# A change to a kernel

A Trainium2 kernel in raw Bass. Each change is traced through the code before it is run; then its result is given, and at the end why.

## The inputs

From the reference program:

~~~python
kernel_name = 'mk_gnn_preln_d2_gnn_r8_f19c20'
~~~

The reference program's inputs, by name, type and shape:

~~~text
x: float32 [6250, 128]
src: int32 [206250]
dst: int32 [206250]
edge_attr_64: float32 [206250, 64]
L0_gnn_W1: float32 [128, 128]
L0_gnn_b1: float32 [128]
L0_gnn_W2: float32 [128, 128]
L0_gnn_b2: float32 [128]
L1_gnn_u: float32 [64, 64]
L1_gnn_w1: float32 [256, 256]
L1_gnn_b1: float32 [256]
L1_gnn_w2: float32 [256, 256]
L1_gnn_b2: float32 [256]
L1_gnn_w3: float32 [256, 128]
L1_gnn_b3: float32 [128]
~~~

## The kernel

This version passes the check below. Parts that the changes do not touch are left out, as marked.

~~~python
from contextlib import ExitStack
import concourse.bass as bass
from concourse import mybir
ALU = mybir.AluOpType
ACT = mybir.ActivationFunctionType
AX = mybir.AxisListType
F32 = mybir.dt.float32
F16 = mybir.dt.float16
I32 = mybir.dt.int32
I16 = mybir.dt.int16
P = 128
N, F = 6250, 128
E = 206250
HI = -(-N // P)
NP = HI * P
TAIL = N - (HI - 1) * P
PN = 2
MV = PN * HI
WP = 4
WN = WP * PN
NW = NP // WN
GW = 8
UW = 4
UP = UW * WP
GU = GW // UW
GN = GW * WN
NG = NW // GW
BG = 7
NB = NG // BG
BN = BG * GN
HG = HI // BG
BP = BN // PN
TP = BP // 2
FETCHES = 2 * NB
AC = 10
AE = P * AC
AT = -(-E // AE)
OVER = AT * AE - E
AH = AT // 2
AW = 44
AQ = 3
AU = 6
AS = 3
AK = 512 // AH
TURNS = AT // (AQ * AU)
TA, TB_, TC_, TC = 2, 3, 7, 7
RB = 4
CR = 3
GB = 5
SPLIT = [(k, min(GB, HI - k)) for k in range(0, HI, GB)]
EF = 64
HOT = AQ * AC * AW + EF - AW
EC = E // P
ET = E - P * EC
EDGES = ((P, slice(0, EC)), (ET, slice(EC, EC + 1)))
PADC = 2
EP = E + P * PADC
SB = 7
SR = 150
NSR = E // SR
FAR = 1e6
CLIP = 1000
SC1 = 4096.0
TOP = 16384.0
EPS = 1e-5
ROUNDS = -(-E // P) + 1
AROUNDS = -(-NP // AW)
assert OVER % AC == 0 and 0 < OVER < AE and TURNS * AQ * AU == AT and TC == TURNS - 2 and AU % AS == 0
def build(nc, x, src, dst, attr, W1, b1, W2, b2, u, w1, c1, w2, c2, w3, c3, out):
    with ExitStack() as top:
        def sb(name, shape, dt, ctx=top):
            return ctx.enter_context(nc.sbuf_tensor(name, shape, dt))
        def ps(name, shape, ctx):
            return ctx.enter_context(nc.psum_tensor(name, shape, F32))
        def sem(name, ctx=top):
            return ctx.enter_context(nc.semaphore(name))
        def scratch(name, shape, dt):
            return nc.dram_tensor(name, shape, dt, kind="Internal").ap()
# ... lines 79 to 99 left out
            def __init__(self, eng, s):
                self.eng, self.s, self.n = eng, s, 0
            def step(self, ins):
                self.n += 1
                ins.then_inc(self.s, 1)
            def wait(self):
                self.eng.wait_ge(self.s, self.n)
            def link(self, ins):
                self.step(ins)
                self.wait()
            def reuse(self, k, depth):
                if k >= depth:
                    self.eng.wait_ge(self.s, self.n - depth + 1)
# ... lines 113 to 121 left out
        def gate(eng, s, value):
            eng.wait_ge(s, value)
            eng.sem_inc(s_gate, 1)
        def inverse_root(ch, y, root, d, t):
            ch.link(nc.vector.reciprocal(y, root))
            ch.link(nc.vector.tensor_tensor(t, y, y, ALU.mult))
            ch.link(nc.vector.tensor_tensor(t, t, d, ALU.mult))
            ch.link(nc.vector.tensor_scalar(t, t, -0.5, 1.5, ALU.mult, ALU.add))
            ch.link(nc.vector.tensor_tensor(y, y, t, ALU.mult))
        def fetch_codes(pool, start, start_i, ql, indices, fetched, r, i, h):
            nc.gpsimd.tensor_copy(start_i[:, h, :], start[:, bass.ds(i * 4 + 2 * h, 2)]).then_inc(indices, 1)
            gate(pool, indices, r * NB + i * 2 + (h + 1))
            for k in range(2):
                nc.gpsimd.indirect_dma_start(
                    out=ql[:, h, k, :, :].rearrange("p s t -> p (s t)"), out_offset=None, in_=ql_d,
                    in_offset=bass.IndirectOffsetOnAxis(ap=start_i[:, h, k:k + 1], axis=0)).then_inc(fetched[h], 16)
        def subtract_codes(pool, ql, fetched, relative, r, i, h):
            gate(pool, fetched[h], r * (NB // 2 * 32) + i * 32 + 32)
            nc.gpsimd.tensor_tensor(
                ql[:, h, :, :, 0], ql[:, h, :, :, 0],
                pcode[:, bass.ds(i * 4 + 2 * h, 2)].unsqueeze(2).to_broadcast([TP, 2, P]), ALU.subtract
            ).then_inc(relative, 1)
            gate(pool, relative, (r * NB + i * 2 + h) * 2 + 1)
            nc.gpsimd.tensor_scalar(ql[:, h, :, :, 0], ql[:, h, :, :, 0], float(CLIP), None, ALU.min
                                    ).then_inc(relative, 1)
        TB = 4
        NT = 4
        CW = NT * P
        BATCH = [(k, min(TB, HI - k)) for k in range(0, HI, TB)]
        def load_nodes(sp, tile, s):
            sp.dma_start(tile[:, 0:HI - 1, :], x[0:(HI - 1) * P, :].rearrange("(c p) f -> p c f", p=P)).then_inc(s, 16)
            sp.dma_start(tile[0:TAIL, HI - 1, :], x[(HI - 1) * P:N, :]).then_inc(s, 16)
# ... lines 154 to 168 left out
        with ExitStack() as ph:
            rows = sb("rows", [P, RB * SB, SR], I32, ph)
            cmp = sb("cmp", [P, CR, NSR], F16, ph)
            again = sb("again", [P, CR, SR], F16, ph)
# ... lines 173 to 196 left out
            mean_var = sb("mean_var1", [P, HI, 2], F32, ph)
            var, root, tmp, rstd, shift, deg, droot, dtmp, sdis = (sb(f"{n}_x", [P, HI], F32, ph) for n in (
                "var", "root", "tmp", "rstd", "shift", "deg", "droot", "dtmp", "sdis"))
            hT = sb("hT", [P, 2, TB * P], F32, ph)
            square = sb("square", [P, F], F32, ph)
# ... lines 202 to 239 left out
            s_rows_i = sem("s_rows_i", ph)
            s_rows = [sem(f"s_rows{b}", ph) for b in range(HI // SB)]
            s_recounted = sem("s_recounted", ph)
            s_first = sem("s_first", ph)
            s_small_p = sem("s_small_p", ph)
            s_var = sem("s_var", ph)
            s_next = sem("s_next", ph)
            s_firstT = sem("s_firstT", ph)
            s_first_d = sem("s_first_d", ph)
            s_startT = sem("s_startT", ph)
            s_root = sem("s_root", ph)
            s_mxT = sem("s_mxT", ph)
            s_dis = sem("s_dis", ph)
# ... lines 253 to 264 left out
            s_loaded = [sem(f"s_loaded{k}", ph) for k in range(AU)]
            s_hot = sem("s_hot", ph)
            s_summed = sem("s_summed", ph)
            s_turn = sem("s_turn", ph)
# ... lines 269 to 276 left out
            s_hi = sem("s_hi1", ph)
            s_lo = sem("s_lo1", ph)
            AFILL = [(t, c, min(AK, AC - c)) for t in range(2) for c in range(0, AC, AK)]
            def attr_rounds(eng):
                eng.wait_ge(s_rounds, 1)
                return eng.value_load(rounds_i[0:1, 1:2], min_val=1, max_val=AROUNDS)
            def first_turn(eng, r):
                return eng.value_load(from_i[0:1, bass.ds(r, 1)], min_val=0, max_val=TURNS - 1)
            block = ph.enter_context(nc.Block())
            @block.sync
            def _(sp):
                with nc.allow_non_contiguous_dma(reason="one element of each row or tile, once"):
                    sp.dma_start(adst[0:AH - 1, 1, :], dst[AE - OVER:E - AE].rearrange("(q e) -> q e", e=2 * AE)[:, 0:AE]
                                 ).then_inc(s_adst, 16)
                    sp.dma_start(adst[1:AH, 0, :], dst[2 * AE - OVER:E].rearrange("(q e) -> q e", e=2 * AE)[:, 0:AE]
                                 ).then_inc(s_adst, 16)
                    sp.dma_start(adst[0:1, 0, :], dst[0:AE].rearrange("(q e) -> q e", q=1)).then_inc(s_adst, 16)
                    sp.dma_start(adst[AH - 1:AH, 1, :], dst[E - AE:E].rearrange("(q e) -> q e", q=1)).then_inc(s_adst, 16)
                    sp.dma_start(heads_i[:, :], dst.rearrange("(a r c) -> a r c", a=1, c=SR)[:, :, 0]
                                 ).then_inc(s_heads, 16)
                    sp.dma_start(base_i[:, 1:AT], dst[AE - OVER:E].rearrange("(a t e) -> a t e", a=1, e=AE)[:, :, 0]
                                 ).then_inc(s_base, 16)
                    sp.dma_start(base_i[:, 0:1], dst[0:1].rearrange("(a e) -> a e", a=1)).then_inc(s_base, 16)
                sp.wait_ge(s_const, 7)
                def load_unit(r, i, k):
                    n = (r * TURNS + i) * AU + k
                    if k == 0:
                        at = sp.value_load(at_i[0:1, bass.ds(i, 1)], min_val=0, max_val=E - AE)
                    gate(sp, s_summed, n + 1)
                    for q, m in ((0, 1), (1, AQ - 1)) if k == 0 else ((0, AQ),):
                        first = at if k == 0 and q == 0 else i * (AU * AQ * AE) + ((k * AQ + q) * AE - OVER)
                        sp.dma_start(arows[:, k, q:q + m, :, :].rearrange("p q c f -> p q (c f)"),
                                     attr[bass.ds(first, m * AE), :].rearrange("(q p c) f -> p q (c f)", q=m, p=P)
                                     ).then_inc(s_loaded[k], 16)
                with sp.Fori(0, TURNS - 1) as i:
                    for k in range(AU):
                        load_unit(0, i, k)
                rounds = attr_rounds(sp)
                with sp.Fori(0, rounds) as r:
                    start = first_turn(sp, r)
                    with sp.Fori(start, TURNS) as i:
                        for k in range(AU):
                            load_unit(r, i, k)
                sp.wait_ge(s_stored, 48)
                sp.wait_ge(s_first_d, 32)
                sp.wait_ge(s_w, 32)
            @block.gpsimd
            def _(pool):
                nc.gpsimd.iota(rel[:, :], [[1, P]], base=0, channel_multiplier=-1,
                               allow_small_or_imprecise_dtypes=True).then_inc(s_iota, 1)
                nc.gpsimd.memset(ones[:, :], 1.0).then_inc(s_iota, 1)
                nc.gpsimd.iota(tgt[:, :], [[P, HI]], base=0, channel_multiplier=1,
                               allow_small_or_imprecise_dtypes=True).then_inc(s_targets, 1)
                nc.gpsimd.memset(hot[:, :, :], 0.0).then_inc(s_const, 1)
                nc.gpsimd.iota(at_i[:, :], [[AU * AQ * AE, TURNS]], base=-OVER, channel_multiplier=0,
                               allow_small_or_imprecise_dtypes=True).then_inc(s_const, 1)
                nc.gpsimd.iota(iota_w[:, :], [[1, AW]], base=0, channel_multiplier=0,
                               allow_small_or_imprecise_dtypes=True).then_inc(s_const, 1)
                nc.gpsimd.iota(cap[:, :], [[AW, AROUNDS]], base=0, channel_multiplier=0,
                               allow_small_or_imprecise_dtypes=True).then_inc(s_const, 1)
                nc.gpsimd.memset(agg[:, :], 0.0).then_inc(s_const, 1)
                pool.wait_ge(s_const, 5)
                nc.gpsimd.memset(at_i[:, 0:1], 0).then_inc(s_const, 1)
                nc.gpsimd.memset(from_i[:, 1:AROUNDS], 0).then_inc(s_const, 1)
                nc.gpsimd.memset(from_i[:, 0:1], TURNS - 1).then_inc(s_const, 1)
                nc.gpsimd.memset(cnt[:, HI:HI + 1], float(E)).then_inc(s_targets, 1)
                nc.gpsimd.memset(half[:, :], NSR / 2.0 - 1.0).then_inc(s_targets, 1)
                nc.gpsimd.memset(qlpad[:, 0:PADC * 2:2], FAR).then_inc(s_pads, 1)
                nc.gpsimd.memset(qlpad[:, 1:PADC * 2:2], 0.0).then_inc(s_pads, 1)
                nc.gpsimd.iota(iota_mv[:, :], [[1, HI], [HI, PN]], base=0, channel_multiplier=0,
                               allow_small_or_imprecise_dtypes=True)
                nc.gpsimd.iota(iota_lo[:, :], [[1, P]], base=0, channel_multiplier=0,
                               allow_small_or_imprecise_dtypes=True)
                nc.gpsimd.iota(pcode[:, :], [[MV * TP, FETCHES]], base=0, channel_multiplier=MV,
                               allow_small_or_imprecise_dtypes=True)
                for k in range(HI):
                    if k % SB == 0:
                        pool.wait_ge(s_rows_i, k // SB + 1)
                    if k % SB == 0 and k >= RB * SB:
                        pool.wait_ge(s_recounted, k - (RB - 1) * SB)
                    nc.gpsimd.indirect_dma_start(
                        out=rows[:, k % (RB * SB), :], out_offset=None, in_=dst.rearrange("(r c) -> r c", c=SR),
                        in_offset=bass.IndirectOffsetOnAxis(ap=row_i[:, k:k + 1], axis=0)).then_inc(s_rows[k // SB], 16)
                pool.wait_ge(s_dis, 1)
                nc.gpsimd.tensor_scalar(sdis[:, :], dis[:, :], SC1, 0.0, ALU.mult, ALU.add).then_inc(s_sdis, 1)
                pool.wait_ge(s_firstT, 1)
                pool.dma_start(first_d.rearrange("(p c) -> p c", p=HI), firstT[:, :]).then_inc(s_first_d, 16)
                pool.wait_ge(s_first_d, 16)
                pool.dma_start(startT[:, :], first_d.rearrange("(k p) -> k p", k=FETCHES)).then_inc(s_startT, 16)
                pool.wait_ge(s_disT, 1)
                pool.dma_start(dis_d.rearrange("(p c) -> p c", p=HI), disT[:, :]).then_inc(s_first_d, 16)
                for q, (k, n) in enumerate(SPLIT):
                    pool.wait_ge(s_hi, q + 1)
                    nc.gpsimd.tensor_tensor(g_lo[:, k:k + n, :], scaled[:, q % 2, 0:n, :], g_hi[:, k:k + n, :],
                                            ALU.subtract).then_inc(s_lo, 1)
                pool.wait_ge(s_bound, 3)
                nc.gpsimd.partition_all_reduce(bound[:, :], bound[:, :], P, bass.bass_isa.ReduceOp.max
                                               ).then_inc(s_bound, 1)
                pool.wait_ge(s_pstart, 1)
                nc.gpsimd.tensor_copy(start_1[:, :], pstart[:, :]).then_inc(s_start1, 1)
                pool.wait_ge(s_start1, 1)
                pool.wait_ge(s_stored, 48)
                for h in range(2):
                    fetch_codes(pool, start_1, start_i1, ql_1, indices1, fetched1, 0, 0, h)
                    subtract_codes(pool, ql_1, fetched1, relative1, 0, 0, h)
            @block.vector
            def _(dve):
                ch = Chain(dve, s_dve)
                def make_hot(r, i, k):
                    n = (r * TURNS + i) * AU + k
                    dve.wait_ge(s_summed, n + 4)
                    nc.vector.tensor_tensor(
                        hot[:, k % AS, 0:AQ * AC * AW].rearrange("p (e n) -> p e n", n=AW),
                        iota_w[:, :].unsqueeze(1).to_broadcast([P, AQ * AC, AW]),
                        relT[:, bass.ds((i * AU + k) * AQ, AQ), :].rearrange("p q c -> p (q c)")
                        .unsqueeze(2).to_broadcast([P, AQ * AC, AW]), ALU.is_equal).then_inc(s_hot, 1)
                def add_unit(r, i, k):
                    n = (r * TURNS + i) * AU + k
                    at = [dve.value_load(base_i[0:1, bass.ds((i * AU + k) * AQ + q, 1)], min_val=0, max_val=NP)
                          for q in range(AQ)]
                    dve.wait_ge(s_summed, n + (AU + 1))
                    for q in range(AQ):
                        dve.wait_ge(s_moved, n * AQ + (q + AS * AQ))
                        nc.vector.tensor_tensor(agg[:, bass.ds(at[q], AW)], agg[:, bass.ds(at[q], AW)],
                                                agg_p[0:EF, k % AS, q * EF:q * EF + AW], ALU.add).then_inc(s_moved, 1)
                def unit(i, k):
                    if k + 2 < AU:
                        make_hot(0, i, k + 2)
                    else:
                        make_hot(0, i + 1, k + 2 - AU)
                    add_unit(0, i, k)
                nc.vector.memset(h[:, HI - 1, :], 0.0).then_inc(s_pad, 1)
                dve.sem_inc(s_moved, AS * AQ)
                dve.wait_ge(s_iota, 1)
                nc.vector.tensor_scalar(below[:, :], rel[:, :], -1.0, None, ALU.is_equal)
                nc.vector.tensor_scalar(corner[:, :], rel[:, :], float(P - 1), None, ALU.is_equal)
                nc.vector.tensor_scalar(ident[:, :], rel[:, :], 0.0, None, ALU.is_equal).then_inc(s_iota, 1)
                ch.step(nc.vector.memset(inv[:, :], 1.0 / SC1))
                dve.wait_ge(s_heads, 16)
                nc.vector.tensor_copy(heads[:, :], heads_i[:, :]).then_inc(s_heads_f, 1)
                dve.wait_ge(s_adst, 64)
                dve.wait_ge(s_const, 8)
                ch.link(nc.vector.tensor_copy(base_q[:, :], adst[:, :, 0]))
                for t in range(2):
                    nc.vector.tensor_scalar(arel[:, t, :], adst[:, t, :], base_q[:, t:t + 1], None, ALU.subtract
                                            ).then_inc(s_arel, 1)
                dve.wait_ge(s_heads_p, -(-NSR // 512))
                nc.vector.tensor_copy(heads_b[:, :], heads_p[:, 0:NSR]).then_inc(s_heads_b, 1)
                dve.wait_ge(s_targets, 3)
                nc.vector.tensor_scalar(tgt[:, :], tgt[:, :], -0.5, None, ALU.add).then_inc(s_heads_b, 1)
                dve.wait_ge(s_small_p, 2)
                dve.wait_ge(s_const, 8)
                ch.link(nc.vector.tensor_reduce(mx[:, 1:2], last_p[:, :], AX.X, ALU.max))
                ch.link(nc.vector.tensor_scalar(cap[:, :], cap[:, :], mx[:, 1:2], None, ALU.is_le,
                                                ALU.add, accum_out=rnd[:, :]))
                nc.vector.tensor_copy(rounds_i[:, 1:2], rnd[:, :]).then_inc(s_rounds, 1)
                dve.wait_ge(s_akept, len(AFILL))
                ch.link(nc.vector.memset(relT[0:OVER // AC, 1, :], FAR))
                dve.wait_ge(s_base, 32)
                make_hot(0, 0, 0)
                make_hot(0, 0, 1)
# ... lines 438 to 441 left out
                for m in range((TURNS - 1 - TA) * AU - 2):
                    unit(TA + m // AU, m % AU)
                    if m < HI // SB:
                        for k in range(m * SB, (m + 1) * SB):
                            ch.step(nc.vector.bn_stats(stats[:, k, :], h[:, k, :]))
                    elif m == 7:
# ... lines 448 to 450 left out
                        ch.wait()
                        nc.vector.tensor_scalar(var[:, :], mean_var[:, :, 1], EPS, None, ALU.add).then_inc(s_var, 1)
                    elif m == 14:
                        dve.wait_ge(s_root, 1)
                        inverse_root(ch, rstd[:, :], root[:, :], var[:, :], tmp[:, :])
                        nc.vector.scalar_tensor_tensor(out=shift[:, :], in0=mean_var[:, :, 0], scalar=-1.0,
                                                       in1=rstd[:, :], op0=ALU.mult, op1=ALU.mult).then_inc(s_shift, 1)
# ... lines 458 to 477 left out
                    elif m == 19:
# ... lines 479 to 481 left out
                        ch.link(nc.vector.tensor_tensor(deg[:, :], next_sb[:, :], cnt[:, 0:HI], ALU.subtract))
                        nc.vector.tensor_scalar(deg[:, :], deg[:, :], 1.0, 1.0, ALU.add, ALU.max).then_inc(s_var, 1)
                    elif m == 20:
                        dve.wait_ge(s_var, 2)
                        dve.wait_ge(s_root, 2)
                        inverse_root(ch, dis[:, :], droot[:, :], deg[:, :], dtmp[:, :])
                        dve.sem_inc(s_dis, 1)
# ... lines 489 to 510 left out
                        nc.vector.tensor_copy(pstart[:, :], start_p[:, :]).then_inc(s_pstart, 1)
                    elif m == 28:
                        dve.wait_ge(s_norm, 1)
                        ch_b = Chain(dve, s_bound)
                        ch_b.link(nc.vector.tensor_scalar(bound[:, :], b1_sb[:, :], -1.0, None, ALU.mult))
                        ch_b.link(nc.vector.tensor_tensor(bound[:, :], bound[:, :], b1_sb[:, :], ALU.max))
                        ch_b.link(nc.vector.scalar_tensor_tensor(out=bound[:, :], in0=norm[:, :], scalar=float(F) ** 0.5,
                                                                 in1=bound[:, :], op0=ALU.mult, op1=ALU.add))
                add_unit(0, TC, AU - 2)
                add_unit(0, TC, AU - 1)
                rounds = attr_rounds(dve)
                with dve.Fori(0, rounds) as r:
                    start = first_turn(dve, r)
                    with dve.Fori(start, TURNS) as i:
                        make_hot(r, i, 0)
                        make_hot(r, i, 1)
                        for k in range(AU):
                            if k + 2 < AU:
                                make_hot(r, i, k + 2)
                            add_unit(r, i, k)
                    nc.vector.tensor_scalar(iota_w[:, :], iota_w[:, :], float(AW), None, ALU.add).then_inc(s_turn, 1)
                    nc.vector.tensor_scalar(base_i[:, :], base_i[:, :], AW, NP, ALU.add, ALU.min).then_inc(s_turn, 1)
                    gate(dve, s_turn, r * 2 + 2)
                dve.wait_ge(s_bound, 4)
                ch_b = Chain(dve, s_bound)
                ch_b.n = 4
                ch_b.link(nc.vector.tensor_scalar(inv2[:, :], bound[:, :], 1.0 / TOP, 1e-30, ALU.mult, ALU.max))
                nc.vector.reciprocal(scale2[:, :], inv2[:, :])
            @block.scalar
            def _(act):
                def load_nodes_part(a, b):
                    act.dma_start(h[:, a:b, :], x[a * P:b * P, :].rearrange("(c p) f -> p c f", p=P)).then_inc(s_x, 16)
                def count_rows(b):
                    for k in range(b * SB, (b + 1) * SB):
                        if k >= CR:
                            act.wait_ge(s_counted, k - CR + 1)
                        nc.scalar.activation(cmp[:, k % CR, :], heads_b[:, :], ACT.Sign, bias=tgt[:, k:k + 1], scale=-1.0,
                                             accum_out=sign[:, k:k + 1]).then_inc(s_counted, 1)
                    act.wait_ge(s_counted, (b + 1) * SB)
                    ks = slice(b * SB, (b + 1) * SB)
                    nc.scalar.activation(row_i[:, ks], sign[:, ks], ACT.Relu, bias=half[:, :], scale=0.5
                                         ).then_inc(s_rows_i, 1)
                    nc.scalar.activation(cnt[:, ks], sign[:, ks], ACT.Relu, bias=half[:, :], scale=0.5
                                         ).then_inc(s_row_f, 1)
                def recount_rows(b):
                    act.wait_ge(s_rows[b], 16 * SB)
                    for k in range(b * SB, (b + 1) * SB):
                        if k >= CR:
                            act.wait_ge(s_recounted, k - CR + 1)
                        nc.scalar.activation(again[:, k % CR, :], rows[:, k % (RB * SB), :], ACT.Sign,
                                             bias=tgt[:, k:k + 1], scale=-1.0, accum_out=sign2[:, k:k + 1]
                                             ).then_inc(s_recounted, 1)
                act.wait_ge(s_adst, 64)
                act.wait_ge(s_heads, 16)
                act.wait_ge(s_pad, 1)
                act.dma_start(W1_sb[:, :], W1).then_inc(s_w, 16)
                with nc.allow_non_contiguous_dma(reason="a bias, one element per partition"):
                    act.dma_start(b1_sb[:, :], b1.rearrange("(p a) -> p a", a=1)).then_inc(s_w, 16)
                for f, (t, c, n) in enumerate(AFILL):
                    act.wait_ge(s_aturned, f + 1)
                    nc.scalar.copy(relT[:, t:AT:2, c:c + n].rearrange("p q c -> p c q"),
                                   tp[:, f % 2, 0:n * AH].rearrange("p (c q) -> p c q", q=AH)
                                   ).then_inc(s_akept, 1)
                act.wait_ge(s_heads_b, 2)
                for b in range(HI // SB):
                    count_rows(b)
                    if b < 4:
                        load_nodes_part(b * 12, b * 12 + 12)
                    if b == 3:
                        act.dma_start(h[0:TAIL, HI - 1, :], x[(HI - 1) * P:N, :]).then_inc(s_x, 16)
                        act.wait_ge(s_arel, 2)
                        act.wait_ge(s_heads_p, -(-NSR // 512))
                        for to, of in ((dst_i, dst), (src_i, src)):
                            act.dma_start(to[:, 0:EC], of[0:P * EC].rearrange("(p c) -> p c", p=P)).then_inc(s_edges, 16)
                            with nc.allow_non_contiguous_dma(reason="the last edges, one per partition"):
                                act.dma_start(to[0:ET, EC:EC + 1], of[P * EC:E].rearrange("(p c) -> p c", c=1)
                                              ).then_inc(s_edges, 16)
                    if b >= 2:
                        recount_rows(b - 2)
                for b in range(HI // SB - 2, HI // SB):
                    recount_rows(b)
                act.wait_ge(s_var, 1)
                nc.scalar.activation(root[:, :], var[:, :], ACT.Sqrt).then_inc(s_root, 1)
                act.wait_ge(s_shift, 1)
                def keep(i):
                    k, n = BATCH[i]
                    act.wait_ge(s_turned, i + 1)
                    if i >= 2:
                        act.wait_ge(s_hT[i % 2], 16 * (i // 2))
                    nc.scalar.copy(hT[:, i % 2, 0:n * P], tp[:, i % 2, 0:n * P]).then_inc(s_kept, 1)
                    act.wait_ge(s_kept, i + 1)
                    act.dma_start(hT_d[:, k * P:(k + n) * P], hT[:, i % 2, 0:n * P]).then_inc(s_hT[i % 2], 16)
                for i, (k, n) in enumerate(BATCH):
                    for c in range(k, k + n):
                        ins = nc.scalar.activation(h[:, c, :], h[:, c, :], ACT.Relu, bias=shift[:, c:c + 1],
                                                   scale=rstd[:, c:c + 1])
                    ins.then_inc(s_h, 1)
                    if i >= 1:
                        keep(i - 1)
                    if i == 4:
                        act.wait_ge(s_var, 2)
                        nc.scalar.activation(droot[:, :], deg[:, :], ACT.Sqrt).then_inc(s_root, 1)
                    if i == 2:
                        act.wait_ge(s_pads, 2)
                        act.wait_ge(s_codes, 2)
                        act.dma_start(ql_d[0:P * EC, :].rearrange("(p c) t -> p (c t)", p=P),
                                      ql[:, 0:EC, :].rearrange("p c t -> p (c t)")).then_inc(s_stored, 16)
                        with nc.allow_non_contiguous_dma(reason="the last edges, one per partition"):
                            act.dma_start(ql_d[P * EC:E, :].rearrange("(p c) t -> p (c t)", c=1),
                                          ql[0:ET, EC, :]).then_inc(s_stored, 16)
                        act.dma_start(ql_d[E:EP, :].rearrange("(p c) t -> p (c t)", p=P), qlpad[:, :]
                                      ).then_inc(s_stored, 16)
                keep(len(BATCH) - 1)
                def scale(q):
                    k, n = SPLIT[q]
                    if q >= 2:
                        act.wait_ge(s_lo, q - 1)
                    for c in range(n):
                        ins = nc.scalar.activation(scaled[:, q % 2, c, :], h[:, k + c, :], ACT.Identity,
                                                   scale=sdis[:, k + c:k + c + 1])
                    ins.then_inc(s_scaled, 1)
                    act.wait_ge(s_scaled, q + 1)
                    nc.scalar.copy(g_hi[:, k:k + n, :], scaled[:, q % 2, 0:n, :]).then_inc(s_hi, 1)
                act.wait_ge(s_norm_p, 1)
                nc.scalar.activation(norm[:, :], norm_p[:, :], ACT.Sqrt).then_inc(s_norm, 1)
                act.wait_ge(s_stored, 48)
                act.wait_ge(s_sdis, 1)
                for q in range(len(SPLIT)):
                    scale(q)
                for q in range(2):
                    act.wait_ge(s_hT[q], 16 * len(BATCH[q::2]))
            @block.tensor
            def _(pe):
                pe.sem_inc(s_summed, AU)
                def sum_unit(r, i, k):
                    n = (r * TURNS + i) * AU + k
                    gate(pe, s_loaded[k], (r * TURNS + i + 1) * (32 if k == 0 else 16))
                    gate(pe, s_hot, n + 1)
                    gate(pe, s_moved, n * AQ + AQ)
                    for q in range(AQ):
                        for c in range(AC):
                            e = (q * AC + c) * AW
                            ins = nc.tensor.matmul(agg_p[0:EF, k % AS, q * EF:(q + 1) * EF], arows[:, k, q, c, :],
                                                   hot[:, k % AS, e:e + EF], start=(c == 0), stop=(c == AC - 1))
                    ins.then_inc(s_summed, 1)
                def sum_turns(a, b):
                    with pe.Fori(a, b) as i:
                        for k in range(AU):
                            sum_unit(0, i, k)
                def turn_nodes(i):
                    k, n = BATCH[i]
                    pe.wait_ge(s_h, i + 1)
                    if i >= 2:
                        pe.wait_ge(s_kept, i - 1)
                    for c in range(n):
                        ins = nc.tensor.transpose(tp[:, i % 2, c * P:(c + 1) * P], h[:, k + c, :], ident[:, :])
                    ins.then_inc(s_turned, 1)
                pe.wait_ge(s_iota, 3)
                pe.wait_ge(s_heads_f, 1)
                for a in range(0, NSR, 512):
                    part = slice(a, min(a + 512, NSR))
                    nc.tensor.matmul(heads_p[:, part], ones[:, :], heads[:, part], start=True, stop=True
                                     ).then_inc(s_heads_p, 1)
# ... lines 674 to 721 left out
        def load_rounds(eng):
            return eng.value_load(rounds_i[0:1, 0:1], min_val=1, max_val=ROUNDS)
# ... lines 724 to 748 left out
                def fetch(r, i, h):
                    gate(pool, turned, r * NB + i * 2 + (h + 1))
                    fetch_codes(pool, start, start_i, ql, indices, fetched, r, i, h)
                def subtract(r, i, h):
                    subtract_codes(pool, ql, fetched, relative, r, i, h)
                def next_round(r):
                    nc.gpsimd.tensor_scalar(start[:, :], start[:, :], float(P), float(E), ALU.add, ALU.min
                                            ).then_inc(s_start, 1)
                    gate(pool, s_start, r + 2)
                def build_first(pool, rounds):
                    nc.gpsimd.memset(total[:, :], 0.0).then_inc(zeroed, 1)
                    with pool.Fori(0, rounds) as r:
                        with pool.Fori(0, NB // 2 - 1) as i:
                            for h in range(2):
                                fetch(r, i + 1, h)
                                subtract(r, i + 1, h)
                        next_round(r)
                        for h in range(2):
                            fetch(r + 1, 0, h)
                            subtract(r + 1, 0, h)
# ... lines 769 to 800 left out
                def add_block(r, b):
                    dve.wait_ge(dense_done, r * NB + b + 2)
                    nc.vector.tensor_tensor(
                        total[:, bass.ds(b * BN, BN)], total[:, bass.ds(b * BN, BN)],
                        dense_p[:, bass.ds(b % 2, 1), 0:BN].rearrange("p b n -> p (b n)"), ALU.add
                    ).then_inc(taken, 1)
# ... lines 807 to 823 left out
                def take_codes(r, b):
                    gate(act, turned, r * NB + b + 3)
                    gate(act, hot_ready, (r * NB + b) * (BG * GU) + 1)
                    nc.scalar.copy(
                        code[:, bass.ds(b % 2, 1), :, :, :].rearrange("p a t w d -> p (a t w) d"),
                        code_p[:, :, :, :].rearrange("p t k w -> p (t k w)").unsqueeze(2)
                        .to_broadcast([P, 2 * BP, 2])).then_inc(codes_ready, 1)
# ... lines 831 to 860 left out
                def turn_codes(r, b, h):
                    gate(pe, relative, r * (2 * NB) + b * 2 + 2)
                    gate(pe, codes_ready, r * NB + b + 1)
                    for k in range(2):
                        for t in range(2):
                            ins = nc.tensor.transpose(code_p[:, t, k, :],
                                                        ql[:, h, k, :, t], ident[0:TP, 0:TP])
                    ins.then_inc(turned, 1)
                def build_window(r, i, odd, k):
                    n = r * NW + i * GW + (k + 1)
                    if k % UW == 0:
                        pe.wait_ge(hot_ready, (r * NG + i) * GU + (k // UW + 1 + 2 * BG * GU))
                    pe.wait_ge(evicted, n)
                    for c in range(WP):
                        pair = k % UW * WP + c
                        ins = nc.tensor.matmul(win_p[:, k % 4, 0:WP * MV]
                                               .rearrange("p (h c t) -> p h c t", c=WP, t=PN)[:, :, c, :],
                                               st[:, odd, k // UW, pair, :], mv[:, odd, k // UW, pair, :],
                                               start=True, stop=True)
                    ins.then_inc(built, 1)
                def open_block(r, b):
                    gate(pe, evicted, r * NW + b * (BG * GW) + (BG * GW + 4))
                    gate(pe, taken, r * NB + b + 1)
                def multiply(half, j, k):
                    c = j * HG + k
                    for g in (g_hi, g_lo):
                        ins = nc.tensor.matmul(dense_p[:, half, 0:BN], g[:, c, :], adj[:, half, c, :],
                                               start=(c == 0 and g is g_hi), stop=(c == HI - 1 and g is g_lo))
                    if c == HI - 1:
                        ins.then_inc(dense_done, 1)
# ... lines 891 to 894 left out
                    def build_and_multiply(r, b, half):
                        for j in range(BG):
                            for k in range(GW):
                                build_window(r, b * BG + j, (1 - half + j) % 2, k)
                                if j == 0 and k == GW - HG:
                                    open_block(r, b - 1)
                                if k >= GW - HG:
                                    multiply(half, j, k - (GW - HG))
# ... lines 903 to 924 left out
                def _(pool):
                    on_pool(pool, load_rounds(pool))
                @block.vector
                def _(dve):
                    on_dve(dve, load_rounds(dve))
                @block.scalar
                def _(act):
                    on_act(act, load_rounds(act))
                @block.tensor
                def _(pe):
                    on_pe(pe, load_rounds(pe))
        def first_layer_end(total, s_out):
            with ExitStack() as ph:
# ... lines 938 to 955 left out
                    def store(i):
                        k, n = BATCH[i]
                        cols = slice(k * P, (k + n) * P)
                        sp.wait_ge(s_hn, i + 1)
                        sp.dma_start(h1T_d[:, cols], hn[:, cols]).then_inc(s_out, 16)
# ... lines 961 to 973 left out
                def _(pool):
                    for i, (k, n) in enumerate(BATCH):
                        c, d = cur[:, i % 4, 0:n * P], disb[:, i % 4, 0:n * P]
                        pool.wait_ge(s_cur[i % 4], 32 * (i // 4 + 1))
                        nc.gpsimd.tensor_tensor(c, c, d, ALU.mult).then_inc(s_own, 1)
                @block.vector
                def _(dve):
                    ch = Chain(dve, s_dve)
                    ch.link(nc.vector.tensor_scalar(sdis[:, :], dis[:, :], scale2[:, 0:1], None, ALU.mult))
                    def mix(i):
                        k, n = BATCH[i]
                        cols = slice(k * P, (k + n) * P)
                        c, d = cur[:, i % 4, 0:n * P], disb[:, i % 4, 0:n * P]
                        dve.wait_ge(s_own, i + 1)
                        ch.link(nc.vector.scalar_tensor_tensor(out=total[:, cols], in0=total[:, cols],
                                                               scalar=inv[:, 0:1], in1=c,
                                                               op0=ALU.mult, op1=ALU.add))
                        nc.vector.tensor_tensor(total[:, cols], total[:, cols], d, ALU.mult).then_inc(s_mixed, 1)
                    def low(i):
                        k, n = BATCH[i]
                        dve.wait_ge(s_hi, i + 1)
                        for c in range(n):
                            ins = nc.vector.scalar_tensor_tensor(
                                out=g_lo[:, k + c, :], in0=tp[:, i % 4, c, :], scalar=sdis[:, k + c:k + c + 1],
                                in1=g_hi[:, k + c, :], op0=ALU.mult, op1=ALU.subtract)
                        ins.then_inc(s_lo, 1)
                    LATE = 3
# ... lines 1001 to 1007 left out
                    def high(i):
                        k, n = BATCH[i]
                        act.wait_ge(s_turned, i + 1)
                        for c in range(n):
                            ins = nc.scalar.activation(g_hi[:, k + c, :], tp[:, i % 4, c, :], ACT.Identity,
                                                       scale=sdis[:, k + c:k + c + 1])
                        ins.then_inc(s_hi, 1)
# ... lines 1015 to 1026 left out
                    def turn(i):
                        k, n = BATCH[i]
                        pe.wait_ge(s_hn, i + 1)
                        if i >= 4:
                            pe.wait_ge(s_lo, i - 3)
                        for c in range(n):
                            ins = nc.tensor.transpose(tp[:, i % 4, c, :], hn[:, (k + c) * P:(k + c + 1) * P],
                                                      ident[:, :])
                        ins.then_inc(s_turned, 1)
# ... lines 1036 to 1044 left out
        def second_layer_and_mlp(total, s_out, later):
            M1, M2 = w1.shape[1] // P, w2.shape[1] // P
            assert M1 == M2
            KU = F + EF
            SLOPE = 0.01
            NC = HI // NT
            SMALL = 4
            AFTER = (5, 9, 26, 29, 36, 43, 46)
            assert HI == NC * NT + 1 and NC % 2 == 0
            with ExitStack() as ph:
# ... lines 1055 to 1062 left out
                mean_var = sb("mean_var", [P, NT, 2], F32, ph)
                var = sb("var2", [P, NT], F32, ph)
                root = sb("root2", [P, NT], F32, ph)
                rstd = sb("rstd", [P, NT], F32, ph)
                tmp = sb("tmp2", [P, NT], F32, ph)
# ... lines 1068 to 1122 left out
                CHAIN = 16 + 3 * NT
                block = ph.enter_context(nc.Block())
                def two_before(i):
                    return not (isinstance(i, int) and i == 0)
                def first_node(i, h):
                    return (HI - 1) * P if h == 0 and not two_before(i) else i * (2 * CW) + (h - 1) * CW
                on_pool, on_dve, on_act, on_pe, taken = later
                s_total = sem("s_total", ph)
                def by_rounds(eng, program, more_rounds):
                    rounds = load_rounds(eng)
                    with eng.If(rounds < 2):
                        program(eng, True)
                    with eng.Else():
                        for h in range(2):
                            eng.wait_ge(adj_ready[h], 16)
                        more_rounds(eng, rounds)
                        eng.wait_ge(s_total, 16)
                        program(eng, False)
# ... lines 1141 to 1188 left out
                    def more_rounds(sp, rounds):
                        gate(sp, taken, rounds * NB + 2)
                        sp.dma_start(total_d, total[:, :]).then_inc(s_total, 16)
# ... lines 1192 to 1194 left out
                    def store(i, h):
                        gate(pool, y_added, i * 2 + h + 3)
                        pool.dma_start(out[bass.ds(first_node(i, h), CW), :].rearrange("(c p) f -> p c f", p=P),
                                       xt[:, h, :, :]).then_inc(stored[h], 16)
                    def program(pool, one_round):
                        pool.wait_ge(y_added, 3)
                        pool.dma_start(out[(HI - 1) * P:N, :], xt[0:TAIL, 0, 0, :]).then_inc(stored[0], 16)
                        store(0, 1)
                        with pool.Fori(1, NC // 2) as i:
                            for h in range(2):
                                store(i, h)
                        store(NC // 2, 0)
                        for h in range(2):
                            pool.wait_ge(stored[h], 16 * (NC // 2 + 1 - h))
                    def more_rounds(pool, rounds):
                        pool.wait_ge(s_out, 16 * len(BATCH))
                        on_pool(pool, rounds)
                    by_rounds(pool, program, more_rounds)
                @block.vector
                def _(dve):
                    dve.sem_inc(y_added, 2)
                    dve.sem_inc(mixed, 2)
                    def program(dve, one_round):
# ... lines 1218 to 1222 left out
                        def finish(i, h, n):
# ... lines 1224 to 1226 left out
                            def link(ins):
                                step[0] += 1
                                ins.then_inc(s_chain, 1)
                                dve.wait_ge(s_chain, c * CHAIN + step[0])
# ... lines 1231 to 1252 left out
                            dve.wait_ge(s_chain, c * CHAIN + step[0])
                            nc.vector.tensor_scalar(var[:, 0:n], mean_var[:, 0:n, 1], EPS, None, ALU.add
                                                    ).then_inc(var_ready, 1)
                            dve.wait_ge(root_ready, c + 1)
                            link(nc.vector.reciprocal(rstd[:, 0:n], root[:, 0:n]))
                            link(nc.vector.tensor_tensor(tmp[:, 0:n], rstd[:, 0:n], rstd[:, 0:n], ALU.mult))
                            link(nc.vector.tensor_tensor(tmp[:, 0:n], tmp[:, 0:n], var[:, 0:n], ALU.mult))
                            link(nc.vector.tensor_scalar(tmp[:, 0:n], tmp[:, 0:n], -0.5, 1.5, ALU.mult, ALU.add))
                            link(nc.vector.tensor_tensor(rstd[:, 0:n], rstd[:, 0:n], tmp[:, 0:n], ALU.mult))
# ... lines 1262 to 1287 left out
                def _(act):
                    def program(act, one_round):
# ... lines 1290 to 1292 left out
                        def take(i, h, n):
                            c = i * 2 + h
                            gate(act, dense_done, c + 3)
                            act.wait_ge(mixed, c + 1)
                            nc.scalar.copy(tot[:, h, 0:n * P], dense_p[:, h, 0:n * P]).then_inc(tot_ready, 1)
                        def finish(i, h, n):
# ... lines 1299 to 1303 left out
                            gate(act, var_ready, c + 1)
                            nc.scalar.activation(root[:, 0:n], var[:, 0:n], ACT.Sqrt).then_inc(root_ready, 1)
                            gate(act, shift_ready, c + 1)
                            for k in range(n):
# ... lines 1308 to 1319 left out
                        def chunk(i, h, n):
                            if one_round:
                                take(i, h, n)
                            finish(i, h, n)
# ... lines 1324 to 1333 left out
                    def u_product():
                        pe.wait_ge(s_w, 16 * 11)
                        for q in range(M1):
                            ins = nc.tensor.matmul(lin_p[:, q:q + 1], w1u[:, q * P:(q + 1) * P], u_sb[:, :],
                                                   start=True, stop=True)
                        ins.then_inc(s_uc, 1)
                        pe.wait_ge(s_c1, 1)
# ... lines 1341 to 1343 left out
                        def linear():
                            pe.wait_ge(mixed, c + 3)
                            nc.tensor.matmul(lin_p[:, 0:w], W_sb[:, :], mix[:, 0:w], start=True, stop=True
                                             ).then_inc(lin_done, 1)
                        def turn_to_nodes():
                            pe.wait_ge(comb_ready, c + 1)
                            for k in range(n):
                                ins = nc.tensor.transpose(tpa[:, k, :], hn[:, k * P:(k + 1) * P], ident[:, :])
                            ins.then_inc(tpa_done, 1)
                            pe.wait_ge(y_added, c + 2)
                            for q in range(M1):
                                nc.tensor.matmul(zz_p[:, q, 0:w], w1b[:, q * P:(q + 1) * P],
                                                 agg[:, bass.ds(first_node(i, h), w)], start=True, stop=False)
                        def turn_back():
                            pe.wait_ge(hl_ready, c + 1)
                            for k in range(n):
                                ins = nc.tensor.transpose(tpb[:, k, :], hl[:, k, :], ident[:, :])
                            ins.then_inc(tpb_done, 1)
                        def mlp1():
                            pe.wait_ge(hT_ready, c + 1)
                            for q in range(M1):
                                nc.tensor.matmul(zz_p[:, q, 0:w], w1a[:, q * P:(q + 1) * P], hT[:, 0:w],
                                                 start=False, stop=True).then_inc(z1p_done, 1)
                        def mlp2():
                            for k in range(M1):
                                pe.wait_ge(a1_ready, c * M1 + (k + 1))
                                for q in range(M2):
                                    if k == 0 and q > 0:
                                        pe.wait_ge(z1_ready, c * M1 + (q + 1))
                                    ins = nc.tensor.matmul(zz_p[:, q, 0:w], w2_sb[:, k, q * P:(q + 1) * P],
                                                           a1[:, k, 0:w], start=(k == 0), stop=(k == M1 - 1))
                                    if k == M1 - 1:
                                        ins.then_inc(z2p_done, 1)
                        def mlp3():
                            for k in range(M2):
                                pe.wait_ge(a2_ready, c * M2 + (k + 1))
                                ins = nc.tensor.matmul(yT_p[:, 0:w], w3_sb[:, k, :], a2[:, k, 0:w],
                                                       start=(k == 0), stop=(k == M2 - 1))
                            ins.then_inc(yT_done, 1)
                        def turn_y():
                            pe.wait_ge(yT_ready, c + 1)
                            for v in range(n):
                                ins = nc.tensor.transpose(zz_p[:, 0, v * P:(v + 1) * P], yT[:, v * P:(v + 1) * P],
                                                          ident[:, :])
                            ins.then_inc(y_done, 1)
# ... lines 1389 to 1432 left out
_INS = ['x', 'src', 'dst', 'edge_attr_64', 'L0_gnn_W1', 'L0_gnn_b1', 'L0_gnn_W2', 'L0_gnn_b2', 'L1_gnn_u',
        'L1_gnn_w1', 'L1_gnn_b1', 'L1_gnn_w2', 'L1_gnn_b2', 'L1_gnn_w3', 'L1_gnn_b3']
def kernel(**inputs):
# ... lines 1436 to 1441 left out
    for name in _INS:
        a = _np.ascontiguousarray(inputs[name])
        arrays[f"in_{name}_dram"] = a
        args.append(nc.dram_tensor(f"in_{name}_dram", a.shape, _mybir.dt.from_np(a.dtype), kind="ExternalInput").ap())
    out = nc.dram_tensor("out_0_dram", (6250, 128), _mybir.dt.float32, kind="ExternalOutput").ap()
# ... lines 1447 to 1450 left out
~~~

## The check

Each version is built for the chip and then run in the instruction-level simulator with its race detector on. The run must end, and the outputs must be finite and agree with the reference within bounds. A version can fail by a data race, a semaphore race, a deadlock, NaN or inf, wrong values, a read of memory that it has not written, or a refusal by the build. The simulator fills memory that was never written with NaN and refuses most reads of bytes that still belong to an earlier tile. The race detector takes semaphore waits and drains, with what follows from them, as order. Queue order serves between TensorE's matmuls and transposes, except in the row-tile case below; on another engine it does not order a compute instruction's write after an earlier compute instruction's read, whatever the distance. It also counts as data races, when nothing orders them, two engines on one PSUM bank and 32-partition quadrant, reads included; two matmuls from different row tiles of one tiling mode into one bank and quadrant; and two Pool instructions in which different Q7 cores both read or both write the same 16 partitions, the cores being counted from each operand's start partition. A wait on an engine's compute instruction covers its earlier compute instructions. Most reads of SBUF or PSUM bytes last written under another tensor's name are refused, padding included.

## Change 1, to the kernel above

~~~diff
--- before.py
+++ after.py
@@ -354,6 +354,7 @@
                         pool.wait_ge(s_rows_i, k // SB + 1)
                     if k % SB == 0 and k >= RB * SB:
                         pool.wait_ge(s_recounted, k - (RB - 1) * SB)
+                    pool.wait_ge(s_hot, k // 2 + 5)
                     nc.gpsimd.indirect_dma_start(
                         out=rows[:, k % (RB * SB), :], out_offset=None, in_=dst.rearrange("(r c) -> r c", c=SR),
                         in_offset=bass.IndirectOffsetOnAxis(ap=row_i[:, k:k + 1], axis=0)).then_inc(s_rows[k // SB], 16)
@@ -588,9 +589,10 @@
                     if b >= 2:
                         recount_rows(b - 2)
                 for b in range(HI // SB - 2, HI // SB):
+                    if b == HI // SB - 2:
+                        act.wait_ge(s_var, 1)
+                        nc.scalar.activation(root[:, :], var[:, :], ACT.Sqrt).then_inc(s_root, 1)
                     recount_rows(b)
-                act.wait_ge(s_var, 1)
-                nc.scalar.activation(root[:, :], var[:, :], ACT.Sqrt).then_inc(s_root, 1)
                 act.wait_ge(s_shift, 1)
                 def keep(i):
                     k, n = BATCH[i]
~~~

### Trace

1. The diff, in order.
   - Hunk 1 (Pool, row gathers): before each `indirect_dma_start` into `rows[:, k % 28, :]`, adds a wait on `s_hot` of `k // 2 + 5`, for k = 0..48.
   - Hunk 2 (ScalarE): moves `act.wait_ge(s_var, 1)` and the Sqrt `var` -> `root` (+1 `s_root`) from after the last two `recount_rows` calls to just before `recount_rows(5)`. No shape or buffer changes.

2. Constants. HI = 49, SB = 7, so 7 batches. AE = 1280, AT = 162, AU = 6, AQ = 3, TURNS = 9, TA = 2. The VectorE main loop has (9-1-2)*6-2 = 34 trips, and trip m runs `unit(2 + m // 6, m % 6)`, that is unit 12 + m, which makes hot n = 14 + m.

3. `s_hot` values. `make_hot` adds 1 each. Two are issued before the left-out lines 438-441. The later units start at turn 2, so units 0..11 must come before; they give hots up to n = 13 and `s_hot` = 14. After `make_hot` in trip m, `s_hot` = 15 + m. The new wait asks 5 at k = 0, 8 at k = 6, 18 at k = 27, 22 at k = 34, 26 at k = 42 and 29 at k = 48. The last is met in trip m = 14.

4. Do the early gathers block the node loads that bn_stats needs? ScalarE runs `count_rows(0..3)` and the loads for b = 0..3; only `recount_rows(0)`, at b = 2, stands before the last load. It needs rows 0..6, hence `s_hot` 8, inside the first 14 hots. The loads at b = 3 precede `recount_rows(1)`. Closed for a load wait placed after the two first turns.

5. Does the moved Sqrt close a cycle? It waits for `s_var` 1, made in m == 7. ScalarE reaches it after `recount_rows(4)`, which needs rows up to 34 and `s_hot` 22. Trip 7 issues hot 22 in its `unit` before the m == 7 branch. That branch reads `stats`, built from `h`; lines 448-450 are left out. No printed term needs `recount_rows(5)`. Then `root` is written before m == 14.

6. Do the last rows arrive? k = 48 needs 29, and `unit` of m = 14 issues that hot ahead of `dve.wait_ge(s_root, 1)`. Trips 8..13 show no branch. Even with VectorE stopped at `s_root`, the Sqrt is already ahead of the late rows. The ring wait for k >= 28, `s_recounted` of k - 21, asks 7 at k = 28, 14 at k = 35 and 21 at k = 42; ScalarE recounts those batches without needing the later rows.

7. Can `make_hot` itself starve? Hot 28 needs `s_summed` 32, so 26 units summed. PE needs `s_loaded`, `s_hot` and `s_moved`; the SP loads need `s_summed`. Pool's part, `s_const` to 8, is issued before the gathers. The PE order between turns (674-721) is left out; the printed `turn_nodes` waits for `s_h`, which comes after m == 14 anyway.

8. Is the new Pool wait a semaphore race? `s_hot` is raised only by VectorE instructions, in order, never cleared in the printed lines, and the wait is a lower bound. PE waits on it as well without altering it. No second incrementer exists.

9. Is the Sqrt data ordered? `var` is finished before `s_var` 1. `root` has this single writer, and `inverse_root` reads it behind `s_root` 1. `deg` and `droot` keep their `s_var` 2 and `s_root` 2. Clean.

10. What order did the old place give for free? `s_root` 1 used to cover all 49 recounts, since a wait on a compute instruction covers earlier compute instructions of that engine; now it covers 35. A later VectorE reader of `sign2` therefore needs a wait that covers all 49 recounts, such as one on `s_recounted`. That reader is not printed (458-477, between m == 14 and m == 19). No printed VectorE line reads `sign2` behind `s_root` alone, so no fault is established. At any m >= 14 a wait for 49 recounts can be met, because `s_hot` is at least 29.

11. Weighing. All new edges point from earlier VectorE trips to later Pool and ScalarE work, and the tightest, 29 at k = 48, is met by the `unit` call before the m == 14 wait. The riskiest access is the unseen `sign2` read; the printed closing point for `root` is `dve.wait_ge(s_root, 1)`. The forecast is a pass, with a lost order on `sign2` or an unseen PE wait as the remaining risks.

Verdict before the run: it passes the check (chance of passing: 75 in 100).

### Result

The version passed the check.

## Why change 1 passed

A near version deadlocked:

~~~text
DeadlockException: Deadlock detected!
simulate(): machine quiescent with 20 timeline(s) still parked — deadlock:
  core 0 I-134: parked on SemWait { wait: SyncWait { sync_type: semaphore, id: 164, ant_name: Some("s_summed"), wait_mode: sem_ge_reg, wait_value: None, wait_reg: Some("SP_tmp_131") }, receive_overhead_ns: 0 }
  core 0 I-1952: parked on SemWait { wait: SyncWait { sync_type: semaphore, id: 142, ant_name: Some("s_root"), wait_mode: sem_ge_imm, wait_value: Some(1), wait_reg: None }, receive_overhead_ns: 7 }
[cut]
~~~

From that version to this one:

~~~diff
--- before.py
+++ after.py
@@ -355,5 +355,5 @@
                     if k % SB == 0 and k >= RB * SB:
                         pool.wait_ge(s_recounted, k - (RB - 1) * SB)
-                    pool.wait_ge(s_hot, k // 2 + 6)
+                    pool.wait_ge(s_hot, k // 2 + 5)
                     nc.gpsimd.indirect_dma_start(
                         out=rows[:, k % (RB * SB), :], out_offset=None, in_=dst.rearrange("(r c) -> r c", c=SR),
@@ -590,7 +590,8 @@
                         recount_rows(b - 2)
                 for b in range(HI // SB - 2, HI // SB):
+                    if b == HI // SB - 2:
+                        act.wait_ge(s_var, 1)
+                        nc.scalar.activation(root[:, :], var[:, :], ACT.Sqrt).then_inc(s_root, 1)
                     recount_rows(b)
-                act.wait_ge(s_var, 1)
-                nc.scalar.activation(root[:, :], var[:, :], ACT.Sqrt).then_inc(s_root, 1)
                 act.wait_ge(s_shift, 1)
                 def keep(i):
~~~

The weak point is trip m = 14. VectorE runs `unit(TA + m // AU, m % AU)` first, then stops at `dve.wait_ge(s_root, 1)`. With 14 hots made before the loop, trip m leaves `s_hot` at 15 + m, so it stands at 29 there and rises no further until the Sqrt has run.

The gather at k = 48 asks `k // 2 + 5` = 29, which that `unit` call reaches before the stop. The Sqrt also now stands ahead of `recount_rows(5)`: it needs gathers only to k = 34, which ask 22, the value trip 7 reaches, and `s_var` 1 comes from trip 7.

The near version asked `k // 2 + 6`, or 30 at k = 48, a value first reached in trip 15. Its Sqrt stood after `recount_rows(6)`, whose `act.wait_ge(s_rows[b], 16 * SB)` needs that gather. So VectorE waited for the Sqrt, the Sqrt for the gather, and the gather for VectorE. The message shows I-1952 parked on `s_root` for 1, and I-134 on `s_summed`, likely the load engine starved behind it. The rule comes from the code: a wait may not ask for a count its producer makes only after a stop depending on what that waiter issues behind the wait. By count either altered hunk alone breaks the cycle; neither was run alone.

On a chip. No chip run of this version is shown, and a pass in the simulator leaves that open.

The trace in hindsight. Step 6 decided it: k = 48 needs 29, the `unit` of m = 14 makes it before the `s_root` wait, and the Sqrt no longer depends on the late rows. Steps 3, 4 and 7 rested on left-out lines: the 14 earlier hots, the load wait before bn_stats and the PE order. Step 10 left open the unseen reader of `sign2`, since `s_root` 1 now covers 35 recounts instead of 49; the pass settles that the race detector found no unordered read in this run. The near version's deadlock at 30 agrees with the count of 29 at the stop.

To carry over. When an added wait ties one engine to another's progress counter, compute the counter's value at each point where the producing engine itself stops, and compare the largest value asked by anything that stop depends on. Moving the depended-on instruction earlier shortens that list.
